# A change to a kernel

A Trainium2 kernel in Tile. Each change is traced through the code before it is run; then its result is given, and at the end why.

## The inputs

From the reference program:

~~~python
kernel_name = 'mk_conv_seq_d4_conv_nchw512_2cd87b'
~~~

The reference program's inputs, by name, type and shape:

~~~text
x: float32 [4, 512, 32, 32]
L0_conv_Wp: float32 [1536, 512]
L0_conv_bp: float32 [1536]
L0_conv_Wo: float32 [512, 512]
L0_conv_bo: float32 [512]
L1_conv_wq: float32 [64, 512]
L1_conv_bq: float32 [64]
L1_conv_wk: float32 [64, 512]
L1_conv_bk: float32 [64]
L1_conv_wv: float32 [512, 512]
L1_conv_bv: float32 [512]
L1_conv_gamma: float32 [1]
L2_conv_norm_w: float32 [512]
L2_conv_w_qkv: float32 [1536, 512]
L2_conv_b_qkv: float32 [1536]
L2_conv_w_proj: float32 [512, 512]
L2_conv_b_proj: float32 [512]
L3_conv_norm_w: float32 [512]
L3_conv_norm_b: float32 [512]
L3_conv_qkv_w: float32 [1536, 512]
L3_conv_qkv_b: float32 [1536]
L3_conv_proj_w: float32 [512, 512]
L3_conv_proj_b: float32 [512]
~~~

## The kernel

This version passes the check below. Parts that the changes do not touch are left out, as marked.

~~~python
# ... lines 1 to 3 stand in the diff
import concourse.bass as bass
import concourse.tile as tile
from concourse import mybir
from concourse._compat import with_exitstack
from concourse.bass_utils import run_bass_kernel_spmd
from concourse.masks import make_identity
F32 = mybir.dt.float32
AF = mybir.ActivationFunctionType
ALU = mybir.AluOpType
AX = mybir.AxisListType
P = 128
B = 4
C = 512
S = 1024
NC = C // P
NT = S // P
TB = 512
NTB = S // TB
QT = TB // P
M = 64
GROUP = 16
LIMIT = 1e18
COLS = [
    ("bqkv0", 12),
    ("bo0", 4),
    ("nw2", 4),
    ("bqkv2", 12),
    ("bo2", 4),
    ("nw3", 4),
    ("nb3", 4),
    ("bqkv3", 12),
    ("bo3", 4),
]
COL = {}
for _name, _n in COLS:
    COL[_name] = sum(n for _, n in COLS[: len(COL)])
NCOLS = sum(n for _, n in COLS)
@with_exitstack
def general_path(ctx: ExitStack, tc: tile.TileContext, d: dict, out: bass.AP):
    nc = tc.nc
    const = ctx.enter_context(tc.tile_pool(name="const", bufs=1))
    xpool = ctx.enter_context(tc.tile_pool(name="xpool", bufs=1))
    wpool = ctx.enter_context(tc.tile_pool(name="wpool", bufs=1))
    work = ctx.enter_context(tc.tile_pool(name="work", bufs=1))
    small = ctx.enter_context(tc.tile_pool(name="small", bufs=4))
    PSUM = bass.MemoryType.PSUM
    ps_acc = ctx.enter_context(tc.tile_pool(name="ps_acc", bufs=2, space=PSUM))
    ps_sc = ctx.enter_context(tc.tile_pool(name="ps_sc", bufs=2, space=PSUM))
    ps_tr = ctx.enter_context(tc.tile_pool(name="ps_tr", bufs=2, space=PSUM))
    def acc_tile():
        return ps_acc.tile([P, TB], F32, tag="acc", name="acc")
    def load_wqkv(src, split=False):
        t = wpool.tile([P, NC, 3 * C], F32, tag="wqkv", name="wqkv")
        v = src.rearrange("(c p) o -> p c o", p=P)
        if split:
            return t, v
        nc.sync.dma_start(t, v)
        return t
    def load_wo(src):
        t = wpool.tile([P, NC, C], F32, tag="wo", name="wo")
        nc.sync.dma_start(t, src.rearrange("(c p) o -> p c o", p=P))
        return t
    xs = [xpool.tile([P, NC, S], F32, tag=f"x{b}", name=f"x{b}") for b in range(B)]
    xin = d["x"].rearrange("b (c p) s -> b p c s", p=P)
    xout = out.rearrange("b (c p) s -> b p c s", p=P)
    cols = const.tile([P, NCOLS], F32, name="cols")
    nc.sync.dma_start(cols, d["cols"])
    wqkv, wview = load_wqkv(d["wqkv0"], split=True)
# ... lines 72 to 74 left out
    wo = load_wo(d["wo0"])
    for b in range(1, B):
        nc.sync.dma_start(xs[b], xin[b])
    wqk1 = work.tile([P, NC, 2 * M], F32, tag="xn", bufs=2, name="wqk1")
    nc.sync.dma_start(wqk1, d["wqk1"].rearrange("(c p) o -> p c o", p=P))
    wv1 = work.tile([P, NC, C], F32, tag="xn", bufs=2, name="wv1")
    nc.sync.dma_start(wv1, d["wv1"].rearrange("(c p) o -> p c o", p=P))
    bq1 = const.tile([M, 1], F32, name="bq1")
    nc.sync.dma_start(bq1, d["bq1"])
    bk1 = const.tile([P, M], F32, name="bk1")
    nc.sync.dma_start(bk1, d["bk1"].partition_broadcast(P))
    gamma = const.tile([P, 1], F32, name="gamma")
    nc.sync.dma_start(gamma, d["gamma"].partition_broadcast(P))
    ident = const.tile([P, P], F32, name="ident")
    make_identity(nc, ident)
    ones = const.tile([P, P], F32, name="ones")
# ... lines 91 to 93 left out
    gmat = const.tile([P, P // GROUP, GROUP], F32, name="gmat")
# ... lines 95 to 103 left out
    def col(name, c, p0=0, p1=P):
        return cols[p0:p1, COL[name] + c : COL[name] + c + 1]
# ... lines 106 to 109 left out
        for tb in range(NTB):
# ... lines 111 to 140 left out
        nk = max(1, hd // P)
        x = xs[b]
        items = [(qb, h, t) for qb in range(NTB) for h in range(heads) for t in range(QT)]
        probs, pts, ots = {}, {}, {}
# ... lines 145 to 152 left out
            ps = ps_sc.tile([P, S], F32, tag="sc", name="sc")
# ... lines 154 to 174 left out
                    work.tile([P, NT // 2, TB], F32, tag="pt", bufs=3, name="pt") for _ in range(2)
# ... lines 176 to 189 left out
                ots[qb] = work.tile([P, NC, TB], F32, tag="ot", name="ot")
# ... lines 191 to 204 left out
        def project_out(qb):
            ot = ots.pop(qb)
            for o in range(NC):
                ps = acc_tile()
                for c in range(NC):
                    nc.tensor.matmul(
                        ps, lhsT=wo[:, c, bass.ts(o, P)], rhs=ot[:, c, :],
                        start=(c == 0), stop=(c == NC - 1),
                    )
                xv = x[:, o, bass.ts(qb, TB)]
                nc.vector.scalar_tensor_tensor(xv, ps, col(bo, o), xv, ALU.add, ALU.add)
                if last:
                    nc.sync.dma_start(xout[b, :, o, bass.ts(qb, TB)], xv)
# ... lines 218 to 234 left out
    def attention_layer(wqkv, wo, bias, bo, heads, norm=None, after_qkv=None, last=False):
        scale = float(C // heads) ** -0.5
        steps = NTB * heads * QT
        ready = {}
        def normed(b, tb):
            ready[b, tb] = norm(b, tb)
        if norm is not None:
            for tb in range(NTB):
                normed(0, tb)
        for b in range(B):
            if norm is None:
                src = lambda tb: xs[b][:, :, bass.ts(tb, TB)]
            else:
                src = lambda tb: ready.pop((b, tb))
            q, k, v = project_qkv(wqkv, bias, scale, src)
            hooks = {}
            if norm is not None and b + 1 < B:
                for tb in range(NTB):
                    hooks[steps // 2 + tb * steps // 4] = lambda tb=tb: normed(b + 1, tb)
            if b == B - 1 and after_qkv is not None:
                after_qkv()
            attention(b, q, k, v, heads, bias, wo, bo, hooks, last)
    attention_layer(wqkv, wo, "bqkv0", "bo0", heads=8)
    wqkv = load_wqkv(d["wqkv2"])
    wo = load_wo(d["wo2"])
    bv1 = work.tile([P, C], F32, tag="pr", bufs=2, name="bv1")
    nc.sync.dma_start(bv1, d["bv1"].partition_broadcast(P))
    def softplus(z, e, u, l):
        nc.vector.scalar_tensor_tensor(e, z, -1.0, z, ALU.mult, ALU.min)
        nc.scalar.activation(e, e, AF.Exp)
        nc.vector.tensor_scalar(u, e, 1.0, None, ALU.add)
        nc.scalar.activation(l, u, AF.Ln)
        nc.vector.scalar_tensor_tensor(u, u, 1.0, e, ALU.subtract, ALU.subtract)
        nc.vector.tensor_tensor(l, l, u, ALU.subtract)
        nc.vector.scalar_tensor_tensor(z, z, 0.0, l, ALU.max, ALU.add)
    def linear_attention(b):
        x = xs[b]
        qbuf = work.tile([P, NC, S], F32, tag="q", name="qbuf")
        qf = qbuf[:M, 0, :]
        for tb in range(NTB):
# ... lines 275 to 282 left out
        kbuf = work.tile([P, 4, NT, M], F32, tag="k", name="kbuf")
        kf = kbuf[:, 0]
        ps = acc_tile()
# ... lines 286 to 303 left out
        gate = small.tile([P, NC], F32, tag="gate", name="gate")
        gsum = small.tile([P, NC], F32, tag="gsum", name="gsum")
# ... lines 306 to 309 left out
        kv = work.tile([M, C], F32, tag="pt", bufs=3, name="kv")
        ps = acc_tile()
# ... lines 312 to 316 left out
        ksum = small.tile([M, M], F32, tag="ksum", bufs=2, name="ksum")
        ps = acc_tile()
# ... lines 319 to 323 left out
        for tb in range(NTB):
# ... lines 325 to 327 left out
            rd = work.tile([M, TB], F32, tag="pt", bufs=3, name="rd")
            nc.vector.reciprocal(rd, ps[:M, :])
            nc.vector.tensor_tensor(qv, qv, rd, ALU.mult)
            for o in range(NC):
                ps = acc_tile()
                nc.tensor.matmul(ps, lhsT=kv[:, bass.ts(o, P)], rhs=qv, start=True, stop=True)
                xv = x[:, o, bass.ts(tb, TB)]
# ... lines 335 to 339 left out
    def layer_norm(b, tb):
        x = xs[b][:, :, bass.ts(tb, TB)]
        xn = work.tile([P, NC, TB], F32, tag="xn", bufs=2, name="ln")
        mean = acc_tile()
        for c in range(NC):
            nc.tensor.matmul(mean, lhsT=ones, rhs=x[:, c, :], start=(c == 0), stop=(c == NC - 1))
        for c in range(NC):
            nc.vector.scalar_tensor_tensor(
                xn[:, c, :], mean, -1.0 / C, x[:, c, :], ALU.mult, ALU.add
            )
        var = acc_tile()
        for c in range(NC):
            sq = work.tile([P, TB], F32, tag="sq", bufs=2, name="sq")
            nc.scalar.activation(sq, xn[:, c, :], AF.Square)
            nc.tensor.matmul(var, lhsT=ones, rhs=sq, start=(c == 0), stop=(c == NC - 1))
        rstd = work.tile([P, TB], F32, tag="sq", bufs=2, name="rstd")
        nc.scalar.activation(rstd, var, AF.Sqrt, bias=eps, scale=1.0 / C)
        nc.vector.reciprocal(rstd, rstd)
        for c in range(NC):
            nc.vector.scalar_tensor_tensor(
                xn[:, c, :], xn[:, c, :], col("nw2", c), rstd, ALU.mult, ALU.mult
            )
        return xn
    wqkv3 = []
    attention_layer(
        wqkv, wo, "bqkv2", "bo2", heads=1, norm=layer_norm,
        after_qkv=lambda: wqkv3.append(load_wqkv(d["wqkv3"])),
    )
    affine = {}
    def group_norm(b, tb):
        x = xs[b]
        if tb == 0:
            stats = small.tile([P, NC, NTB, nc.vector.BN_STATS_DIM], F32, tag="st", bufs=1, name="st")
            mv = small.tile([P, NC, 2], F32, tag="mv", bufs=1, name="mv")
            for c in range(NC):
                for t in range(NTB):
                    nc.vector.bn_stats(stats[:, c, t, :], x[:, c, bass.ts(t, TB)])
                nc.vector.bn_aggr(mv[:, c, :], stats[:, c, :, :].rearrange("p t s -> p (t s)"))
            g = gmat.rearrange("p a b -> p (a b)")
            ps = acc_tile()
            nc.tensor.matmul(
                ps[:, : 2 * NC], lhsT=g, rhs=mv.rearrange("p c s -> p (c s)"), start=True, stop=True
            )
            gs = small.tile([P, NC, 2], F32, tag="gs", bufs=1, name="gs")
            nc.vector.tensor_copy(gs.rearrange("p c s -> p (c s)"), ps[:, : 2 * NC])
            gm, gv = gs[:, :, 0], gs[:, :, 1]
            dm = small.tile([P, NC], F32, tag="dm", bufs=1, name="dm")
            nc.vector.tensor_tensor(dm, mv[:, :, 0], gm, ALU.subtract)
            nc.vector.tensor_tensor(dm, dm, dm, ALU.mult)
            ps = acc_tile()
            nc.tensor.matmul(ps[:, :NC], lhsT=g, rhs=dm, start=True, stop=True)
            a = small.tile([P, NC], F32, tag="ga", bufs=2, name="ga")
            sh = small.tile([P, NC], F32, tag="gb", bufs=2, name="gb")
            nc.vector.tensor_tensor(a, ps[:, :NC], gv, ALU.add)
            nc.scalar.activation(a, a, AF.Sqrt, bias=eps)
            nc.vector.reciprocal(a, a)
            nc.vector.tensor_tensor(a, a, cols[:, COL["nw3"] : COL["nw3"] + NC], ALU.mult)
            nc.vector.tensor_tensor(sh, gm, a, ALU.mult)
            nc.vector.tensor_tensor(sh, cols[:, COL["nb3"] : COL["nb3"] + NC], sh, ALU.subtract)
            affine[b] = a, sh
        a, sh = affine[b]
        xn = work.tile([P, NC, TB], F32, tag="xn", bufs=2, name="gn")
        for c in range(NC):
            nc.vector.tensor_scalar(
                xn[:, c, :], x[:, c, bass.ts(tb, TB)], a[:, c : c + 1], sh[:, c : c + 1],
                ALU.mult, ALU.add,
            )
        return xn
    wo = load_wo(d["wo3"])
    attention_layer(wqkv3[0], wo, "bqkv3", "bo3", heads=4, norm=group_norm, last=True)
@with_exitstack
def plain_path(ctx: ExitStack, tc: tile.TileContext, d: dict, out: bass.AP, count):
    nc = tc.nc
    const = ctx.enter_context(tc.tile_pool(name="const", bufs=1))
# ... lines 414 to 431 stand in the diff
        nc.sync.dma_start(t, src.rearrange("(c p) o -> p c o", p=P))
        return t
    def load_bv(src):
        t = wpool.tile([P, C], F32, tag="bv", name="bv")
        nc.sync.dma_start(t, src.partition_broadcast(P))
        return t
    xs = [xpool.tile([P, NC, S], F32, tag=f"x{b}", name=f"x{b}") for b in range(B)]
    xin = d["x"].rearrange("b (c p) s -> b p c s", p=P)
# ... lines 440 to 469 stand in the diff
        out=gmat, in_=gmat, pattern=[[-GROUP, P // GROUP], [0, GROUP]],
        compare_op=ALU.is_ge, fill=0.0, base=0, channel_multiplier=1,
    )
    nc.gpsimd.affine_select(
        out=gmat, in_=gmat, pattern=[[GROUP, P // GROUP], [0, GROUP]],
        compare_op=ALU.is_ge, fill=0.0, base=GROUP - 1, channel_multiplier=-1,
# ... lines 476 to 487 stand in the diff
        v = work.tile([P, NT, C], F32, tag="v", name="v")
        for tb in range(NTB):
# ... lines 490 to 500 stand in the diff
                    )
                else:
# ... lines 503 to 520 stand in the diff
        x = xs[b]
        groups = NC // nk
        nsteps = NT if pair else NT // 2
        steps = [
            (qb, g, i) for qb in range(NTB) for g in range(groups) for i in range(nsteps)
        ]
# ... lines 527 to 547 stand in the diff
                nc.vector.tensor_tensor(acc, acc, pt, ALU.add)
            if i == nsteps - 1 and not pair:
                nc.vector.tensor_tensor(acc[:, 0, :], acc[:, 0, :], acc[:, 1, :], ALU.add)
        def values(n):
            qb, g, i = steps[n]
            pt = pts.pop(n)
            if i == 0:
                outs[qb, g] = [acc_tile() for _ in range(nk)]
            for s in range(2):
                j = i if pair else 2 * i + s
                first, final = j == 0, j == NT - 1
                for m, ps in enumerate(outs[qb, g]):
                    c0 = (g * nk + m) * P
                    if pair:
                        ps = ps[s * hd : (s + 1) * hd, :]
                        lhsT = v[:, j, c0 + s * hd : c0 + (s + 1) * hd]
                    else:
                        lhsT = v[:, j, c0 : c0 + P]
# ... lines 566 to 572 stand in the diff
                        ps[s * hd : (s + 1) * hd, :], lhsT=ones[:, :hd], rhs=acc[:, s, :],
                        start=True, stop=True,
# ... lines 575 to 602 stand in the diff
                    nc.sync.dma_start(xout[b, :, o, bass.ts(qb, TB)], xv)
        per = 2 if pair else 1
        parts = []
        for m in range(0, len(steps) + 2, per):
            for n in range(m, m + per):
                if n < len(steps):
                    scores(n)
            for n in range(m, m + per):
                if n >= 2:
# ... lines 612 to 658 stand in the diff
        nc.vector.tensor_scalar(u, e, 1.0, None, ALU.add)
        nc.scalar.activation(l, u, AF.Ln)
        nc.vector.scalar_tensor_tensor(u, u, 1.0, e, ALU.subtract, ALU.subtract)
        nc.vector.tensor_tensor(l, l, u, ALU.subtract)
# ... lines 663 to 768 stand in the diff
            mv = small.tile([P, NC, 2], F32, tag="mv", bufs=1, name="mv")
            for c in range(NC):
# ... lines 771 to 816 stand in the diff
    flag = ctx.enter_context(tc.tile_pool(name="flag", bufs=1))
    count = flag.tile([1, 1], mybir.dt.int32, name="count")
    plain_path(tc, d, out, count)
    good = nc.values_load(count, min_val=0, max_val=P)
    with tc.If(good < P):
        general_path(tc, d, out)
def kernel(**inputs):
    f = {n: np.asarray(a) for n, a in inputs.items()}
    t = lambda a: np.ascontiguousarray(a.T)
    by_part = lambda a: a.reshape(8, 3, 64, -1).transpose(1, 0, 2, 3).reshape(1536, -1)
    vectors = [
# ... lines 828 to 830 left out
        f["L2_conv_b_qkv"],
# ... lines 832 to 837 left out
    arrays = {
        "x": np.ascontiguousarray(f["x"].reshape(B, C, S)),
        "cols": t(np.concatenate(vectors).reshape(NCOLS, P)),
        "wqkv0": t(by_part(f["L0_conv_Wp"])),
        "wo0": t(f["L0_conv_Wo"]),
        "wqk1": t(np.concatenate([f["L1_conv_wq"], f["L1_conv_wk"]])),
        "wv1": t(f["L1_conv_wv"]),
        "bq1": np.ascontiguousarray(f["L1_conv_bq"].reshape(M, 1)),
        "bk1": np.ascontiguousarray(f["L1_conv_bk"]),
        "bv1": np.ascontiguousarray(f["L1_conv_bv"]),
        "gamma": np.ascontiguousarray(f["L1_conv_gamma"]),
        "wqkv2": t(f["L2_conv_w_qkv"]),
# ... lines 850 to 857 stand in the diff
    d = {
        n: nc.dram_tensor(f"in_{n}", a.shape, mybir.dt.from_np(a.dtype), kind="ExternalInput").ap()
        for n, a in arrays.items()
    }
    out = nc.dram_tensor("out_0", (B, C, S), F32, kind="ExternalOutput").ap()
    with tile.TileContext(nc) as tc:
        conv_seq(tc, d, out)
    r = run_bass_kernel_spmd(nc, [{f"in_{n}": a for n, a in arrays.items()}], core_ids=[0])
    return np.asarray(r.results[0]["out_0"]).reshape(B, C, 32, 32)
~~~

## The check

Each version is built for the chip and then run in the instruction-level simulator with its race detector on. The run must end, and the outputs must be finite and agree with the reference within bounds. A version can fail by a data race, a semaphore race, a deadlock, NaN or inf, wrong values, a read of memory that it has not written, or a refusal by the build. The simulator fills memory that was never written with NaN and refuses most reads of bytes that still belong to an earlier tile. Tile gives a tile its slot at its first write; tiles of one tag take their slots in the order in which the code first writes them, while other ready work may be reordered; a deadlock over slots is found when the kernel is built.

## Change 1, to the kernel above

~~~diff
--- before.py
+++ after.py
@@ -1,3 +1,4 @@
+import itertools
 from contextlib import ExitStack
 import numpy as np
 import concourse.bacc as bacc
@@ -414,18 +415,25 @@
     xpool = ctx.enter_context(tc.tile_pool(name="xpool", bufs=1))
     wpool = ctx.enter_context(tc.tile_pool(name="wpool", bufs=1))
     work = ctx.enter_context(tc.tile_pool(name="work", bufs=1))
-    small = ctx.enter_context(tc.tile_pool(name="small", bufs=4))
+    small = ctx.enter_context(tc.tile_pool(name="small", bufs=2))
     PSUM = bass.MemoryType.PSUM
     ps_acc = ctx.enter_context(tc.tile_pool(name="ps_acc", bufs=4, space=PSUM))
     ps_sc = ctx.enter_context(tc.tile_pool(name="ps_sc", bufs=2, space=PSUM))
     def acc_tile():
         return ps_acc.tile([P, TB], F32, tag="acc", name="acc")
-    def load_wqkv(src, split=False):
+    def two_tile(name):
+        return ps_sc.tile([P, 2, TB], F32, tag="sc", name=name)
+    def row_tile(name):
+        return work.tile([P, TB], F32, tag="row", bufs=3, name=name)
+    def pt_tile(name):
+        return work.tile([P, 2, TB], F32, tag="pt", bufs=4, name=name)
+    def sum_tile(name):
+        return work.tile([P, 2, TB], F32, tag="sum", bufs=2, name=name)
+    def chunks_tile(tag, name, bufs=1):
+        return work.tile([P, NC, TB], F32, tag=tag, bufs=bufs, name=name)
+    def load_wqkv(src):
         t = wpool.tile([P, NC, 3 * C], F32, tag="wqkv", name="wqkv")
-        v = src.rearrange("(c p) o -> p c o", p=P)
-        if split:
-            return t, v
-        nc.sync.dma_start(t, v)
+        nc.sync.dma_start(t, src.rearrange("(c p) o -> p c o", p=P))
         return t
     def load_wo(src):
         t = wpool.tile([P, NC, C], F32, tag="wo", name="wo")
@@ -440,30 +448,37 @@
     xout = out.rearrange("b (c p) s -> b p c s", p=P)
     cols = const.tile([P, NCOLS], F32, name="cols")
     nc.sync.dma_start(cols, d["cols"])
-    wqkv, wview = load_wqkv(d["wqkv0"], split=True)
+    wqkv0 = wpool.tile([P, NC, 3 * C], F32, tag="wqkv", name="wqkv")
+    wview = d["wqkv0"].rearrange("(c p) o -> p c o", p=P)
     for c in range(NC):
         nc.sync.dma_start(xs[0][:, c, :], xin[0, :, c, :])
-        nc.sync.dma_start(wqkv[:, c, :], wview[:, c, :])
-    bv = load_bv(d["bv0"])
-    wo = load_wo(d["wo0"])
+        nc.sync.dma_start(wqkv0[:, c, :], wview[:, c, :])
+    bv0 = load_bv(d["bv0"])
+    wo0 = load_wo(d["wo0"])
     for b in range(1, B):
         nc.sync.dma_start(xs[b], xin[b])
-    wqk1 = work.tile([P, NC, 2 * M], F32, tag="xn", bufs=2, name="wqk1")
+    wv1 = chunks_tile("xn", "wv1", 2)
+    nc.sync.dma_start(wv1, d["wv1"].rearrange("(c p) o -> p c o", p=P))
+    block1 = chunks_tile("xn", "block1", 2)
+    wqk1 = block1[:, 0, :].rearrange("p (c o) -> p c o", c=NC)
     nc.sync.dma_start(wqk1, d["wqk1"].rearrange("(c p) o -> p c o", p=P))
-    wv1 = work.tile([P, NC, C], F32, tag="xn", bufs=2, name="wv1")
-    nc.sync.dma_start(wv1, d["wv1"].rearrange("(c p) o -> p c o", p=P))
-    bq1 = const.tile([M, 1], F32, name="bq1")
-    nc.sync.dma_start(bq1, d["bq1"])
-    bk1 = const.tile([P, M], F32, name="bk1")
-    nc.sync.dma_start(bk1, d["bk1"].partition_broadcast(P))
+    feat = block1[:, 1:3, :].rearrange("p a s -> p (a s)")
+    kv = block1[:M, 3, :]
+    bv1 = const.tile([M, C], F32, name="bv1")
+    nc.sync.dma_start(bv1, d["bv1"].partition_broadcast(M))
+    bqk1 = const.tile([P, 1], F32, name="bqk1")
+    nc.sync.dma_start(bqk1, d["bqk1"])
     gamma = const.tile([P, 1], F32, name="gamma")
     nc.sync.dma_start(gamma, d["gamma"].partition_broadcast(P))
+    ident = const.tile([P, P], F32, name="ident")
+    make_identity(nc, ident)
     ones = const.tile([P, P], F32, name="ones")
     nc.vector.memset(ones, 1.0)
     eps = const.tile([P, 1], F32, name="eps")
     nc.vector.memset(eps, 1e-5)
-    top = const.tile([P, TB], F32, name="top")
-    nc.vector.memset(top, 0.0)
+    UNITS = B * NTB * (NC + 1 + NC)
+    tops = const.tile([P, 2, UNITS], F32, name="tops")
+    unit = itertools.count()
     gmat = const.tile([P, P // GROUP, GROUP], F32, name="gmat")
     nc.vector.memset(gmat, 1.0 / GROUP)
     nc.gpsimd.affine_select(
@@ -476,12 +491,24 @@
     )
     def col(name, c, p0=0, p1=P):
         return cols[p0:p1, COL[name] + c : COL[name] + c + 1]
-    later = []
+    def product(ps, lhs, rhs):
+        for c in range(NC):
+            nc.tensor.matmul(ps, lhsT=lhs(c), rhs=rhs(c), start=(c == 0), stop=(c == NC - 1))
+    later, pieces = [], []
     def tick():
         for item in later:
             item[0] -= 1
         while later and later[0][0] <= 0:
             later.pop(0)[1]()
+    def slot():
+        tick()
+        if pieces:
+            pieces.pop(0)()
+    def flush():
+        while later:
+            later.pop(0)[1]()
+        while pieces:
+            pieces.pop(0)()
     def project_qkv(wqkv, bv, bias, scale, src):
         q = work.tile([P, NC, S], F32, tag="q", name="q")
         k = work.tile([P, NC, S], F32, tag="k", name="k")
@@ -490,11 +517,7 @@
             xb = src(tb)
             for o in range(2 * NC):
                 ps = acc_tile()
-                for c in range(NC):
-                    nc.tensor.matmul(
-                        ps, lhsT=wqkv[:, c, bass.ts(o, P)], rhs=xb[:, c, :],
-                        start=(c == 0), stop=(c == NC - 1),
-                    )
+                product(ps, lambda c: wqkv[:, c, bass.ts(o, P)], lambda c: xb[:, c, :])
                 if o < NC:
                     nc.vector.tensor_scalar(
                         q[:, o, bass.ts(tb, TB)], ps, col(bias, o), scale, ALU.add, ALU.mult
@@ -503,18 +526,16 @@
                     nc.scalar.activation(
                         k[:, o - NC, bass.ts(tb, TB)], ps, AF.Identity, bias=col(bias, o)
                     )
-                tick()
+                slot()
             for t in range(QT):
                 ps = acc_tile()
-                for c in range(NC):
-                    nc.tensor.matmul(
-                        ps, lhsT=xb[:, c, bass.ts(t, P)], rhs=wqkv[:, c, 2 * C : 3 * C],
-                        start=(c == 0), stop=(c == NC - 1),
-                    )
+                product(
+                    ps, lambda c: xb[:, c, bass.ts(t, P)], lambda c: wqkv[:, c, 2 * C : 3 * C]
+                )
                 nc.vector.tensor_tensor(v[:, tb * QT + t, :], ps, bv, ALU.add)
-                tick()
+                slot()
         return q, k, v
-    def attention(b, q, k, v, heads, wo, bo, hooks, last):
+    def attention(b, q, key, v, heads, wo, bo, hooks={}, last=False):
         hd = C // heads
         nk = max(1, hd // P)
         pair = hd < P
@@ -527,21 +548,21 @@
         pts, accs, outs, ots = {}, {}, {}, {}
         def scores(n):
             qb, g, i = steps[n]
-            ps = ps_sc.tile([P, 2, TB], F32, tag="sc", name="sc")
+            ps = two_tile("sc")
             for s in range(2):
                 p0, p1 = (s * hd, (s + 1) * hd) if pair else (0, P)
                 j = i if pair else 2 * i + s
                 for m in range(nk):
                     c = g * nk + m
                     nc.tensor.matmul(
-                        ps[:, s, :], lhsT=k[p0:p1, c, bass.ts(j, P)],
-                        rhs=q[p0:p1, c, bass.ts(qb, TB)], start=(m == 0), stop=(m == nk - 1),
-                    )
-            pt = work.tile([P, 2, TB], F32, tag="pt", bufs=4, name="pt")
+                        ps[:, s, :], lhsT=key(c, j)[p0:p1, :], rhs=q[p0:p1, c, bass.ts(qb, TB)],
+                        start=(m == 0), stop=(m == nk - 1),
+                    )
+            pt = pt_tile("pt")
             nc.scalar.activation(pt, ps, AF.Exp)
             pts[n] = pt
             if i == 1:
-                accs[qb, g] = acc = work.tile([P, 2, TB], F32, tag="sum", bufs=2, name="sum")
+                accs[qb, g] = acc = sum_tile("sum")
                 nc.vector.tensor_tensor(acc, pts[n - 1], pt, ALU.add)
             elif i > 1:
                 acc = accs[qb, g]
@@ -566,7 +587,7 @@
                     nc.tensor.matmul(ps, lhsT=lhsT, rhs=pt[:, s, :], start=first, stop=final)
         def normalise(qb, g):
             acc = accs.pop((qb, g))
-            ps = ps_sc.tile([P, 2, TB], F32, tag="sc", name="rowsum")[:, 0, :]
+            ps = acc_tile() if groups > 1 else two_tile("rowsum")[:, 0, :]
             if pair:
                 for s in range(2):
                     nc.tensor.matmul(
@@ -575,28 +596,29 @@
                     )
             else:
                 nc.tensor.matmul(ps, lhsT=ones, rhs=acc[:, 0, :], start=True, stop=True)
-            rd = work.tile([P, TB], F32, tag="sq", bufs=3, name="rd")
+            rd = row_tile("rd")
             nc.vector.reciprocal(rd, ps)
-            nc.vector.tensor_tensor(top, top, ps, ALU.max)
-            if g == 0:
-                ots[qb] = work.tile([P, NC, TB], F32, tag="ot", name="ot")
-            for m, o in enumerate(outs.pop((qb, g))):
-                nc.vector.tensor_tensor(ots[qb][:, g * nk + m, :], o, rd, ALU.mult)
-            nc.vector.tensor_tensor(top, top, rd, ALU.max)
+            n = next(unit)
+            if wo is None:
+                for m, o in enumerate(outs.pop((qb, g))):
+                    t = row_tile("t")
+                    nc.vector.tensor_tensor(t, o, rd, ALU.mult)
+                    xv = x[:, m, bass.ts(qb, TB)]
+                    nc.vector.scalar_tensor_tensor(
+                        xv, t, bo[:, m : m + 1], xv, ALU.add, ALU.add
+                    )
+            else:
+                if g == 0:
+                    ots[qb] = chunks_tile("ot", "ot")
+                for m, o in enumerate(outs.pop((qb, g))):
+                    nc.vector.tensor_tensor(ots[qb][:, g * nk + m, :], o, rd, ALU.mult)
+            nc.vector.tensor_reduce(tops[:, 0, n : n + 1], ps, AX.X, ALU.max)
+            nc.vector.tensor_reduce(tops[:, 1, n : n + 1], rd, AX.X, ALU.max)
         def project_out(qb):
             ot = ots.pop(qb)
             for o in range(NC):
-                if groups > 1:
-                    ps = acc_tile()
-                else:
-                    if o % 2 == 0:
-                        two = ps_sc.tile([P, 2, TB], F32, tag="sc", name="proj")
-                    ps = two[:, o % 2, :]
-                for c in range(NC):
-                    nc.tensor.matmul(
-                        ps, lhsT=wo[:, c, bass.ts(o, P)], rhs=ot[:, c, :],
-                        start=(c == 0), stop=(c == NC - 1),
-                    )
+                ps = acc_tile()
+                product(ps, lambda c: wo[:, c, bass.ts(o, P)], lambda c: ot[:, c, :])
                 xv = x[:, o, bass.ts(qb, TB)]
                 nc.vector.scalar_tensor_tensor(xv, ps, col(bo, o), xv, ALU.add, ALU.add)
                 if last:
@@ -612,47 +634,18 @@
                     values(n - 2)
                     qb, g, i = steps[n - 2]
                     tick()
-                    if i == nsteps - 1:
+                    if i == nsteps - 1 and groups == 1:
+                        normalise(qb, g)
+                    elif i == nsteps - 1:
                         later.append([1, lambda qb=qb, g=g: normalise(qb, g)])
                         if g == groups - 1:
-                            later.append([3, lambda qb=qb: project_out(qb)])
-                while parts:
-                    parts.pop()()
-                if n in hooks and (rest := hooks[n]()):
-                    parts.append(rest)
-    def flush():
-        while later:
-            later.pop(0)[1]()
-    def attention_layer(wqkv, wo, bv, bias, bo, heads, norm=None, after_qkv=None, last=False):
-        scale = float(C // heads) ** -0.5
-        nsteps = NTB * min(heads, NC) * (NT if heads > NC else NT // 2)
-        ready = {}
-        def normed(b, tb):
-            ready[b, tb], rest = norm(b, tb)
-            return rest
-        if norm is not None:
-            for rest in [normed(0, tb) for tb in range(NTB)]:
-                if rest:
-                    rest()
-        for b in range(B):
-            if norm is None:
-                src = lambda tb: xs[b][:, :, bass.ts(tb, TB)]
-            else:
-                src = lambda tb: ready.pop((b, tb))
-            q, k, v = project_qkv(wqkv, bv, bias, scale, src)
-            flush()
-            hooks = {}
-            if norm is not None and b + 1 < B:
-                for tb in range(NTB):
-                    hooks[nsteps // 2 + tb * nsteps // 4] = lambda tb=tb: normed(b + 1, tb)
-            if b == B - 1 and after_qkv is not None:
-                after_qkv()
-            attention(b, q, k, v, heads, wo, bo, hooks, last)
-        flush()
-    attention_layer(wqkv, wo, bv, "bqkv0", "bo0", heads=8)
-    wqkv = load_wqkv(d["wqkv2"])
-    wo = load_wo(d["wo2"])
-    bv1 = load_bv(d["bv1"])
+                            later.append([2 * per + 1, lambda qb=qb: project_out(qb)])
+                if parts:
+                    parts.pop(0)()
+                if n in hooks:
+                    parts.extend(hooks[n]())
+        while parts:
+            parts.pop(0)()
     def softplus(z, e, u, l):
         nc.vector.scalar_tensor_tensor(e, z, -1.0, z, ALU.mult, ALU.min)
         nc.scalar.activation(e, e, AF.Exp)
@@ -663,106 +656,158 @@
         nc.vector.scalar_tensor_tensor(z, z, 0.0, l, ALU.max, ALU.add)
     def linear_attention(b):
         x = xs[b]
-        qbuf = work.tile([P, NC, S], F32, tag="q", name="qbuf")
-        qf = qbuf[:M, 0, :]
-        for tb in range(NTB):
-            ps = acc_tile()
+        t = {}
+        flat = lambda tile: tile.rearrange("p a s -> p (a s)")
+        def features(tb):
+            if tb == 0:
+                t["ps"] = two_tile("feat")
+            product(
+                t["ps"][:, tb, :], lambda c: wqk1[:, c, :], lambda c: x[:, c, bass.ts(tb, TB)]
+            )
+            if tb == NTB - 1:
+                nc.scalar.activation(feat, flat(t.pop("ps")), AF.Identity, bias=bqk1)
+                softplus(feat, flat(sum_tile("e")), flat(sum_tile("u")), flat(pt_tile("l")))
+        def gates():
+            gate = t["gate"] = small.tile([P, NC], F32, tag="gate", name="gate")
+            gsum = small.tile([P, NC], F32, tag="gsum", name="gsum")
+            nc.vector.tensor_reduce(gate, x, AX.X, ALU.max)
             for c in range(NC):
+                copy = flat(pt_tile("copy"))
+                nc.scalar.activation(copy, x[:, c, :], AF.Identity, accum_out=gsum[:, c : c + 1])
+            nc.vector.scalar_tensor_tensor(gate, gsum, 1.0 / S, gate, ALU.mult, ALU.add)
+            nc.vector.tensor_scalar(gate, gate, gamma, None, ALU.mult)
+        def transpose_x(i):
+            ps = two_tile("xt")
+            for s in range(2):
+                for c in range(NC):
+                    nc.tensor.transpose(
+                        ps[:, s, bass.ts(c, P)], x[:, c, bass.ts(2 * i + s, P)], ident
+                    )
+            t["xt", i] = pt_tile("xt")
+            if i % 2:
+                nc.vector.tensor_copy(t["xt", i], ps)
+            else:
+                nc.scalar.copy(t["xt", i], ps)
+        def transpose_keys():
+            ps = two_tile("keys")[:, 0, :]
+            for j in range(NT):
+                nc.tensor.transpose(ps[:, bass.ts(j, M)], feat[M:, bass.ts(j, P)], ident[M:, M:])
+            kf = row_tile("kf")
+            nc.scalar.copy(kf, ps)
+            t["kf"] = kf.rearrange("p (t m) -> p t m", m=M)
+            t["part"] = small.tile([P, M], F32, tag="kpart", name="kpart")
+            nc.vector.tensor_reduce(t["part"], kf.rearrange("p (t m) -> p m t", m=M), AX.X, ALU.add)
+        def keys_times_x(i):
+            if i == 0:
+                t["kx"] = acc_tile()
+            xt = t.pop(("xt", i))
+            for s in range(2):
+                j = 2 * i + s
                 nc.tensor.matmul(
-                    ps[:M, :], lhsT=wqk1[:, c, 0:M], rhs=x[:, c, bass.ts(tb, TB)],
-                    start=(c == 0), stop=(c == NC - 1),
-                )
-            nc.scalar.activation(qf[:, bass.ts(tb, TB)], ps[:M, :], AF.Identity, bias=bq1)
-        softplus(qf, qbuf[:M, 1, :], qbuf[:M, 2, :], qbuf[:M, 3, :])
-        kbuf = work.tile([P, 4, NT, M], F32, tag="k", name="kbuf")
-        kf = kbuf[:, 0]
-        ps = acc_tile()
-        for t in range(NT):
+                    t["kx"][:M, :], lhsT=t["kf"][:, j, :], rhs=xt[:, s, :],
+                    start=(j == 0), stop=(j == NT - 1),
+                )
+            if i == NT // 2 - 1:
+                kx = sum_tile("kx")[:M, 0, :]
+                nc.scalar.copy(kx, t["kx"][:M, :])
+                t["kx"] = kx
+        def sum_keys():
+            ps = two_tile("ksum")[:M, 0, :M]
+            nc.tensor.matmul(ps, lhsT=t["part"], rhs=ones[:, :M], start=True, stop=True)
+            t["ksum"] = small.tile([M, M], F32, tag="ksum", name="ksum")
+            nc.vector.tensor_scalar(t["ksum"], ps, 1e-6, None, ALU.add)
+            t["kcol"] = small.tile([M, 1], F32, tag="kcol", name="kcol")
+            nc.vector.tensor_copy(t["kcol"], ps[:, :1])
+        def divide_queries():
+            ps = two_tile("denom")
+            for tb in range(NTB):
+                nc.tensor.matmul(
+                    ps[:M, tb, :], lhsT=t["ksum"], rhs=feat[:M, bass.ts(tb, TB)],
+                    start=True, stop=True,
+                )
+            for tb in range(NTB):
+                qv = feat[:M, bass.ts(tb, TB)]
+                rd = row_tile("rdq")[:M, :]
+                nc.vector.reciprocal(rd, ps[:M, tb, :])
+                nc.vector.tensor_tensor(qv, qv, rd, ALU.mult)
+        def transpose_kx():
+            ps = two_tile("kxt")[:, 0, : NC * M]
             for c in range(NC):
+                nc.tensor.transpose(
+                    ps[:, bass.ts(c, M)], t["kx"][:, bass.ts(c, P)], ident[:M, :M]
+                )
+            t["kxt"] = small.tile([P, NC, M], F32, tag="kxt", bufs=1, name="kxt")
+            nc.scalar.copy(t["kxt"].rearrange("p c m -> p (c m)"), ps)
+        def keys_times_values():
+            ps = two_tile("kv")[:M, 0, :]
+            product(ps, lambda c: t["kxt"][:, c, :], lambda c: wv1[:, c, :])
+            nc.vector.scalar_tensor_tensor(kv, bv1, t["kcol"], ps, ALU.mult, ALU.add)
+        def update(tb, half):
+            ps = two_tile("upd")
+            for s in range(2):
                 nc.tensor.matmul(
-                    ps[:, bass.ts(t, M)], lhsT=x[:, c, bass.ts(t, P)], rhs=wqk1[:, c, M : 2 * M],
-                    start=(c == 0), stop=(c == NC - 1),
-                )
-        for t in range(NT):
-            nc.vector.tensor_tensor(kf[:, t, :], ps[:, bass.ts(t, M)], bk1, ALU.add)
-        softplus(kf, kbuf[:, 1], kbuf[:, 2], kbuf[:, 3])
-        v = work.tile([P, NT, C], F32, tag="v", name="v1")
-        for t in range(NT):
-            ps = acc_tile()
-            for c in range(NC):
-                nc.tensor.matmul(
-                    ps, lhsT=x[:, c, bass.ts(t, P)], rhs=wv1[:, c, :],
-                    start=(c == 0), stop=(c == NC - 1),
-                )
-            nc.vector.tensor_tensor(v[:, t, :], ps, bv1, ALU.add)
-        gate = small.tile([P, NC], F32, tag="gate", name="gate")
-        gsum = small.tile([P, NC], F32, tag="gsum", name="gsum")
-        nc.vector.tensor_reduce(gate, x, AX.X, ALU.max)
-        nc.vector.tensor_reduce(gsum, x, AX.X, ALU.add)
-        nc.vector.scalar_tensor_tensor(gate, gsum, 1.0 / S, gate, ALU.mult, ALU.add)
-        nc.vector.tensor_scalar(gate, gate, gamma, None, ALU.mult)
-        kv = work.tile([M, C], F32, tag="ot", name="kv")
-        ps = acc_tile()
-        for t in range(NT):
-            nc.tensor.matmul(
-                ps[:M, :], lhsT=kf[:, t, :], rhs=v[:, t, :], start=(t == 0), stop=(t == NT - 1)
-            )
-        nc.scalar.copy(kv, ps[:M, :])
-        ksum = small.tile([M, M], F32, tag="ksum", bufs=2, name="ksum")
-        ps = acc_tile()
-        for t in range(NT):
-            nc.tensor.matmul(
-                ps[:M, :M], lhsT=kf[:, t, :], rhs=ones[:, :M], start=(t == 0), stop=(t == NT - 1)
-            )
-        nc.vector.tensor_scalar(ksum, ps[:M, :M], 1e-6, None, ALU.add)
-        for tb in range(NTB):
-            qv = qf[:, bass.ts(tb, TB)]
-            ps = acc_tile()
-            nc.tensor.matmul(ps[:M, :], lhsT=ksum, rhs=qv, start=True, stop=True)
-            rd = work.tile([M, TB], F32, tag="sq", bufs=3, name="rd")
-            nc.vector.reciprocal(rd, ps[:M, :])
-            nc.vector.tensor_tensor(qv, qv, rd, ALU.mult)
-            for o in range(NC):
-                ps = acc_tile()
-                nc.tensor.matmul(ps, lhsT=kv[:, bass.ts(o, P)], rhs=qv, start=True, stop=True)
+                    ps[:, s, :], lhsT=kv[:, bass.ts(2 * half + s, P)],
+                    rhs=feat[:M, bass.ts(tb, TB)], start=True, stop=True,
+                )
+            for s in range(2):
+                o = 2 * half + s
                 xv = x[:, o, bass.ts(tb, TB)]
                 nc.vector.scalar_tensor_tensor(
-                    xv, ps, gate[:, o : o + 1], xv, ALU.mult, ALU.add
-                )
-    for b in range(B):
-        linear_attention(b)
-    def layer_norm(b, tb):
+                    xv, ps[:, s, :], t["gate"][:, o : o + 1], xv, ALU.mult, ALU.add
+                )
+        def both(*fs):
+            return lambda: [f() for f in fs]
+        return [
+            lambda: features(0),
+            lambda: features(1),
+            lambda: transpose_x(0),
+            lambda: transpose_x(1),
+            lambda: transpose_x(2),
+            gates,
+            transpose_keys,
+            lambda: transpose_x(3),
+            both(lambda: keys_times_x(0), lambda: keys_times_x(1)),
+            both(sum_keys, lambda: keys_times_x(2)),
+            both(divide_queries, lambda: keys_times_x(3)),
+            transpose_kx,
+            keys_times_values,
+            *[lambda tb=tb, h=h: update(tb, h) for tb in range(NTB) for h in range(2)],
+        ]
+    def layer_norm(b, tb, xn):
         x = xs[b][:, :, bass.ts(tb, TB)]
-        xn = work.tile([P, NC, TB], F32, tag="xn", bufs=2, name="ln")
-        ps = ps_sc.tile([P, 2, TB], F32, tag="sc", name="lnsums")
-        mean, var = ps[:, 0, :], ps[:, 1, :]
-        for c in range(NC):
-            nc.tensor.matmul(mean, lhsT=ones, rhs=x[:, c, :], start=(c == 0), stop=(c == NC - 1))
-        for c in range(NC):
-            nc.vector.scalar_tensor_tensor(
-                xn[:, c, :], mean, -1.0 / C, x[:, c, :], ALU.mult, ALU.add
-            )
-        def rest():
+        t = {}
+        def center():
+            s = row_tile("s")
+            nc.vector.tensor_tensor(s, x[:, 0, :], x[:, 1, :], ALU.add)
+            for c in range(2, NC):
+                nc.vector.tensor_tensor(s, s, x[:, c, :], ALU.add)
+            t["ps"] = two_tile("lnsums")
+            mean = t["ps"][:, 0, :]
+            nc.tensor.matmul(mean, lhsT=ones, rhs=s, start=True, stop=True)
             for c in range(NC):
-                sq = work.tile([P, TB], F32, tag="sq", bufs=3, name="sq")
+                nc.vector.scalar_tensor_tensor(
+                    xn[:, c, :], mean, -1.0 / C, x[:, c, :], ALU.mult, ALU.add
+                )
+            for c in range(NC):
+                sq = row_tile("sq")
                 nc.scalar.activation(sq, xn[:, c, :], AF.Square)
-                nc.tensor.matmul(var, lhsT=ones, rhs=sq, start=(c == 0), stop=(c == NC - 1))
-            rstd = work.tile([P, TB], F32, tag="sq", bufs=3, name="rstd")
+                if c == 0:
+                    t["sq"] = sq
+                else:
+                    nc.vector.tensor_tensor(t["sq"], t["sq"], sq, ALU.add)
+        def scale():
+            var = t["ps"][:, 1, :]
+            nc.tensor.matmul(var, lhsT=ones, rhs=t["sq"], start=True, stop=True)
+            rstd = row_tile("rstd")
             nc.scalar.activation(rstd, var, AF.Sqrt, bias=eps, scale=1.0 / C)
             nc.vector.reciprocal(rstd, rstd)
             for c in range(NC):
                 nc.vector.scalar_tensor_tensor(
                     xn[:, c, :], xn[:, c, :], col("nw2", c), rstd, ALU.mult, ALU.mult
                 )
-        return xn, rest
-    bv = load_bv(d["bv2"])
-    wqkv3 = []
-    attention_layer(
-        wqkv, wo, bv, "bqkv2", "bo2", heads=1, norm=layer_norm,
-        after_qkv=lambda: wqkv3.append(load_wqkv(d["wqkv3"])),
-    )
+        return [center, scale]
     affine = {}
-    def group_norm(b, tb):
+    def group_norm(b, tb, xn):
         x = xs[b]
         if tb == 0:
             stats = small.tile([P, NC, NTB, nc.vector.BN_STATS_DIM], F32, tag="st", bufs=1, name="st")
@@ -771,46 +816,155 @@
                 for t in range(NTB):
                     nc.vector.bn_stats(stats[:, c, t, :], x[:, c, bass.ts(t, TB)])
                 nc.vector.bn_aggr(mv[:, c, :], stats[:, c, :, :].rearrange("p t s -> p (t s)"))
-            g = gmat.rearrange("p a b -> p (a b)")
-            ps = acc_tile()
+        g = gmat.rearrange("p a b -> p (a b)")
+        t = {}
+        def means():
+            ps = two_tile("gmean")[:, 0, : 2 * NC]
             nc.tensor.matmul(
-                ps[:, : 2 * NC], lhsT=g, rhs=mv.rearrange("p c s -> p (c s)"), start=True, stop=True
+                ps, lhsT=g, rhs=mv.rearrange("p c s -> p (c s)"), start=True, stop=True
             )
-            gs = small.tile([P, NC, 2], F32, tag="gs", bufs=1, name="gs")
-            nc.vector.tensor_copy(gs.rearrange("p c s -> p (c s)"), ps[:, : 2 * NC])
-            gm, gv = gs[:, :, 0], gs[:, :, 1]
-            dm = small.tile([P, NC], F32, tag="dm", bufs=1, name="dm")
-            nc.vector.tensor_tensor(dm, mv[:, :, 0], gm, ALU.subtract)
+            gs = t["gs"] = small.tile([P, NC, 2], F32, tag="gs", bufs=1, name="gs")
+            nc.vector.tensor_copy(gs.rearrange("p c s -> p (c s)"), ps)
+            dm = t["dm"] = small.tile([P, NC], F32, tag="dm", bufs=1, name="dm")
+            nc.vector.tensor_tensor(dm, mv[:, :, 0], gs[:, :, 0], ALU.subtract)
             nc.vector.tensor_tensor(dm, dm, dm, ALU.mult)
-            ps = acc_tile()
-            nc.tensor.matmul(ps[:, :NC], lhsT=g, rhs=dm, start=True, stop=True)
-            a = small.tile([P, NC], F32, tag="ga", bufs=2, name="ga")
-            sh = small.tile([P, NC], F32, tag="gb", bufs=2, name="gb")
-            nc.vector.tensor_tensor(a, ps[:, :NC], gv, ALU.add)
+        def variances():
+            gm, gv = t["gs"][:, :, 0], t["gs"][:, :, 1]
+            ps = two_tile("gvar")[:, 0, :NC]
+            nc.tensor.matmul(ps, lhsT=g, rhs=t["dm"], start=True, stop=True)
+            a = small.tile([P, NC], F32, tag="ga", name="ga")
+            sh = small.tile([P, NC], F32, tag="gb", name="gb")
+            nc.vector.tensor_tensor(a, ps, gv, ALU.add)
             nc.scalar.activation(a, a, AF.Sqrt, bias=eps)
             nc.vector.reciprocal(a, a)
             nc.vector.tensor_tensor(a, a, cols[:, COL["nw3"] : COL["nw3"] + NC], ALU.mult)
             nc.vector.tensor_tensor(sh, gm, a, ALU.mult)
             nc.vector.tensor_tensor(sh, cols[:, COL["nb3"] : COL["nb3"] + NC], sh, ALU.subtract)
             affine[b] = a, sh
-        a, sh = affine[b]
-        xn = work.tile([P, NC, TB], F32, tag="xn", bufs=2, name="gn")
-        for c in range(NC):
-            nc.vector.tensor_scalar(
-                xn[:, c, :], x[:, c, bass.ts(tb, TB)], a[:, c : c + 1], sh[:, c : c + 1],
-                ALU.mult, ALU.add,
+        def scale():
+            a, sh = affine[b]
+            for c in range(NC):
+                nc.vector.tensor_scalar(
+                    xn[:, c, :], x[:, c, bass.ts(tb, TB)], a[:, c : c + 1], sh[:, c : c + 1],
+                    ALU.mult, ALU.add,
+                )
+        return [means, variances, scale] if tb == 0 else [scale]
+    with tc.manual_schedule(engines={mybir.EngineType.PE}):
+        for b in range(B):
+            if b > 0:
+                pieces.extend([lambda: None] * 5 + linear_attention(b - 1))
+            q, k, v = project_qkv(
+                wqkv0, bv0, "bqkv0", 64.0**-0.5, lambda tb: xs[b][:, :, bass.ts(tb, TB)]
             )
-        return xn, None
-    wo = load_wo(d["wo3"])
-    bv = load_bv(d["bv3"])
-    attention_layer(wqkv3[0], wo, bv, "bqkv3", "bo3", heads=4, norm=group_norm, last=True)
-    ok = const.tile([P, TB], F32, name="ok")
-    nc.vector.tensor_scalar(ok, top, LIMIT, None, ALU.is_le)
-    row = const.tile([P, 1], F32, name="row")
-    nc.vector.tensor_reduce(row, ok, AX.X, ALU.min)
-    ps = acc_tile()
-    nc.tensor.matmul(ps[:1, :1], lhsT=row, rhs=ones[:, :1], start=True, stop=True)
-    nc.vector.tensor_copy(count, ps[:1, :1])
+            flush()
+            attention(b, q, lambda c, j: k[:, c, bass.ts(j, P)], v, 8, wo0, "bo0")
+        w2 = wpool.tile([P, 3 * NC, C], F32, tag="wqkv", name="w2")
+        nc.sync.dma_start(w2, d["w2"].rearrange("(c p) o -> p c o", p=P))
+        flush()
+        wo2 = load_wo(d["wo2"])
+        def normed_tiles(b):
+            if b % 2 == 0:
+                t = work.tile([P, NTB, NC, TB], F32, tag="k", name="ln")
+                return [t[:, tb, :, :] for tb in range(NTB)]
+            return [chunks_tile("xn", "ln", 2) for _ in range(NTB)]
+        xn = normed_tiles(0)
+        norms = [layer_norm(0, tb, xn[tb]) for tb in range(NTB)]
+        lin = linear_attention(B - 1)
+        norms[0][0]()
+        pieces.extend([lin[0], lin[1], norms[0][1], norms[1][0], lin[2], norms[1][1], *lin[3:]])
+        gq = chunks_tile("ot", "gq")
+        hv = w2[:, :NC, :]
+        for dst, left, right in ((gq, 0, w2[:, NC : 2 * NC, :]), (hv, 2 * NC, wo2)):
+            for o in range(NC):
+                ps = acc_tile()
+                product(
+                    ps, lambda c: w2[:, left + c, bass.ts(o, P)], lambda c: right[:, c, :]
+                )
+                nc.scalar.copy(dst[:, o, :], ps)
+                slot()
+            if dst is gq:
+                ps = acc_tile()
+                for o in range(NC):
+                    product(
+                        ps[:, o : o + 1], lambda c: w2[:, NC + c, bass.ts(o, P)],
+                        lambda c: col("bqkv2", c),
+                    )
+                    product(
+                        ps[:, NC + o : NC + o + 1], lambda c: wo2[:, c, bass.ts(o, P)],
+                        lambda c: col("bqkv2", 2 * NC + c),
+                    )
+                uq = const.tile([P, NC], F32, name="uq")
+                nc.vector.tensor_scalar(uq, ps[:, :NC], float(C) ** -0.5, None, ALU.mult)
+                bo2 = const.tile([P, NC], F32, name="bo2")
+                nc.vector.tensor_tensor(
+                    bo2, ps[:, NC : 2 * NC], cols[:, COL["bo2"] : COL["bo2"] + NC], ALU.add
+                )
+        wo3 = load_wo(d["wo3"])
+        bv3 = load_bv(d["bv3"])
+        for b in range(B):
+            q = work.tile([P, NC, S], F32, tag="q", name="q")
+            v = work.tile([P, NT, C], F32, tag="v", name="v")
+            for tb in range(NTB):
+                for o in range(NC):
+                    if b > 0 and tb == 0 and o < 2:
+                        two = two_tile("first") if o == 0 else two
+                        ps = two[:, o, :]
+                    else:
+                        ps = acc_tile()
+                    product(ps, lambda c: gq[:, c, bass.ts(o, P)], lambda c: xn[tb][:, c, :])
+                    nc.scalar.activation(
+                        q[:, o, bass.ts(tb, TB)], ps, AF.Identity, bias=uq[:, o : o + 1],
+                        scale=float(C) ** -0.5,
+                    )
+                    slot()
+                for t in range(QT):
+                    ps = acc_tile()
+                    product(ps, lambda c: xn[tb][:, c, bass.ts(t, P)], lambda c: hv[:, c, :])
+                    nc.vector.tensor_copy(v[:, tb * QT + t, :], ps)
+                    slot()
+            flush()
+            hooks = {}
+            if b + 1 < B:
+                after = normed_tiles(b + 1)
+                for tb in range(NTB):
+                    hooks[2 + 2 * tb] = lambda tb=tb: layer_norm(b + 1, tb, after[tb])
+            else:
+                wqkv3 = load_wqkv(d["wqkv3"])
+                first = chunks_tile("ot", "gn")
+                hooks[1] = lambda: group_norm(0, 0, first)
+            attention(
+                b, q, lambda c, j: xn[j // QT][:, c, bass.ts(j % QT, P)], v, 1, None, bo2, hooks
+            )
+            if b + 1 < B:
+                xn = after
+        def group_normed(b, tb, ready):
+            ready[tb] = chunks_tile("xn", "gn", 2)
+            return group_norm(b, tb, ready[tb])
+        ready = {0: first}
+        for part in group_normed(0, 1, ready):
+            part()
+        for b in range(B):
+            q, k, v = project_qkv(wqkv3, bv3, "bqkv3", 128.0**-0.5, lambda tb: ready[tb])
+            flush()
+            hooks = {}
+            if b + 1 < B:
+                ready = {}
+                for tb in range(NTB):
+                    hooks[NT + tb * NT] = (
+                        lambda tb=tb, ready=ready: group_normed(b + 1, tb, ready)
+                    )
+            attention(
+                b, q, lambda c, j: k[:, c, bass.ts(j, P)], v, 4, wo3, "bo3", hooks, True
+            )
+        flush()
+        assert next(unit) == UNITS
+        ok = const.tile([P, 2 * UNITS], F32, name="ok")
+        nc.vector.tensor_scalar(ok, tops.rearrange("p a n -> p (a n)"), LIMIT, None, ALU.is_le)
+        row = const.tile([P, 1], F32, name="row")
+        nc.vector.tensor_reduce(row, ok, AX.X, ALU.min)
+        ps = acc_tile()
+        nc.tensor.matmul(ps[:1, :1], lhsT=row, rhs=ones[:, :1], start=True, stop=True)
+        nc.vector.tensor_copy(count, ps[:1, :1])
 @with_exitstack
 def conv_seq(ctx: ExitStack, tc: tile.TileContext, d: dict, out: bass.AP):
     nc = tc.nc
@@ -850,8 +1004,11 @@
         "wo2": t(f["L2_conv_w_proj"]),
         "wqkv3": t(f["L3_conv_qkv_w"]),
         "wo3": t(f["L3_conv_proj_w"]),
+        "bqk1": np.ascontiguousarray(
+            np.concatenate([f["L1_conv_bq"], f["L1_conv_bk"]]).reshape(2 * M, 1)
+        ),
         "bv0": np.ascontiguousarray(by_part(f["L0_conv_bp"]).ravel()[2 * C :]),
-        "bv2": np.ascontiguousarray(f["L2_conv_b_qkv"][2 * C :]),
+        "w2": np.ascontiguousarray(f["L2_conv_w_qkv"]),
         "bv3": np.ascontiguousarray(f["L3_conv_qkv_b"][2 * C :]),
     }
     nc = bacc.Bacc("TRN2", target_bir_lowering=False, num_devices=1)
~~~

### Trace

1. Hunks in order.
- `import itertools`.
- Pools and helpers: `small` bufs 4→2; helpers for the tags sc, row (3 slots, replacing sq), pt, sum and xn/ot.
- Loads: `block1` (tag xn) is carved into `wqk1`, `feat` and `kv`; new `bv1 [M, C]`, `bqk1`, `ident`, `tops [P, 2, UNITS]`.
- `product`, `slot`, `flush` and the list `pieces`.
- `attention`: takes a `key` function, rowsum moves to acc when `groups > 1`, and there is a `wo is None` path.
- `linear_attention` and both norms become lists of closures.
- The layers are written out under `tc.manual_schedule(engines={PE})`; layer 2 uses the fused weights `gq` and `hv` held in `w2`/ot.
- Host: `bqk1` and `w2` are added, `bv2` is dropped.

2. SBUF per partition, each small tile rounded to 32 B.
- xs: 4·16384 = 65536. wpool: 24576+8192+2048 = 34816.
- work: q, k, v 49152; row 6144; pt 16384; sum 8192; xn 16384; ot 8192; total 104448.
- const: cols 256 (60 columns), bv1 2048, bqk1 32, gamma 32, ident 512, ones 512, eps 32, tops 576, gmat 512, uq 32, bo2 32, ok 576, row 32 = 5184.
- small: gate 64, gsum 64, kpart 512, ksum 512, kcol 64, kxt 1024, st 192 (six stats words), mv, gs and dm 96, ga and gb 128 = 2656. flag: 32.
- Sum: 212672. The Trainium skill's SBUF page gives about 208 KiB usable, 212992 B. It fits, tightly. `general_path` opens its pools after these close. PSUM is 4 + 2·2 = 8 banks.

3. Does `tops` get every column? UNITS = 4·2·(4+1+4) = 72. Layer 0 normalises 2·4 per batch (pairs, groups 4), layer 2 normalises 2, layer 3 normalises 8: 18·4 = 72. Each call writes `tops[:, 0, n]` and `tops[:, 1, n]` on 128 partitions, so the final `tensor_scalar` reads only written bytes, and the assert holds.

4. Do linear-attention pieces run before x is final? After attention(b-1), `later` holds normalise at 1 and project_out at 2·2+1 = 5. `slot()` ticks first: slot 1 normalises, slot 5 projects, and the five `lambda: None` occupy slots 1 to 5. `features(0)` falls in slot 6. The list has 17 pieces, 22 in all, against 2·(8+4) = 24 slots, and `flush()` follows. x is updated first.

5. Data inside the pieces.
- `features`: `wqk1[:, c, :]` gives 128 outputs, q on partitions 0–63 and k on 64–127; `bqk1` is the same concatenation. Both banks are written before `flat(ps)` is read at tb = 1.
- `transpose_keys` takes `feat[M:, ...]` with `ident[M:, M:]`, both starting at partition 64; eight 64-column outputs fill 512.
- `kx` accumulates j = 0..7 with matching `kf[:, j, :]` and `xt[:, s, :]`.
- `kv = bv1*kcol + kx·wv` equals kfᵀ(xᵀwv + bv), with `kcol` taken before 1e-6 is added. It has one PSUM input, and its SBUF operands start at partition 0.
- Several transposes share a bank, but nothing accumulates there, so clearing bits costs nothing by the skill's PSUM page.

6. Slots in the pieces, with PE fixed to program order. Could a tile wait on a release that comes later in the code?
- pt: xt 0, 1 and 2 hold three; `gates` copies rotate through the fourth; then xt 3 takes it. `l` was released after softplus.
- sum: the last `acc` ends at slot 1; e and u take both slots at slot 7; kx comes later.
- row: kf plus one rdq.
- acc: kx, one projection, and at most a pending output.
- sc: `feat` spans two slots while projections use acc.
No tag exceeds its count.

7. The mixed phase for b = 3: `norms[0][0]()` holds `lnsums`, then lin[0] and lin[1] hold `feat`: two sc slots. norms[0][1] releases the first. norms[1][0] plus lin[2] make two again, released by norms[1][1]. In row, `t["sq"]` plus a second `sq` or `rstd` stay within 3. Of 20 pieces, 8 run during the weight products, so both norms are finished before batch 0 reads `xn`; the rest run in its projections and flush before `normed_tiles(1)` takes the xn slots of `wv1` and `block1`.

8. Fused weights. `w2` keeps [out, in] rows. `gq[a, b]` = Σ Wq[out, a]·Wk[out, b], so the q product gives WkᵀWq·xn, plus `uq` = scale·Wkᵀbq. The dropped term q·bk is constant across keys and cancels in softmax. `hv` = WvᵀWoᵀ, and `bo2` = Wo·bv + bo, correct as weights sum to 1. `hv` overwrites `w2[:, :NC]` only after the `gq` products read Wq, a dependency Tile tracks. The `uq` columns share a bank, but each group finishes before the next start, and data survives the bit clear.

9. Layer 2 attention: steps = 8. hooks[2] gives center at m=3 and scale at m=4; hooks[4] gives m=5 and m=6. Normalise runs at m=5 and m=9. At m=4, sc holds `lnsums` and one score tile; at m=5, the score, the rowsum and then `lnsums` succeed each other. The four acc tiles of qb 0 are read by `normalise` at m=5, before values(4) at m=6 writes four more. sum holds two from scores(5) until that normalise. No cycle appears.

10. Normalised tiles: even batches use tag k, odd ones xn twice. Batch 2's `ln` is first written in attention(1), after attention(0) last read the old k tile; batch 3 likewise follows batch 1. `first` takes ot only after the last `gq` read. `group_norm(0, 0)` runs at b = 3, when xs[0] is final. For tb = 1 the unbound `mv` is reached only from `means`, which is not returned.

11. Layer 3: steps = 32, hooks at 8 and 16; `ready` is bound as a default. ot: project_out fires after 3 ticks and the next qb's g = 0 normalise two steps after it, so the one slot rotates. `wqkv3`, `wo3` and `bv3` load after the last reads of `w2`, `wo2` and `bv0`.

12. Weighing. No certain fault was found. The residual risks are the tight SBUF margin and the fixed PE order over two sc slots. The riskiest new access is `lnsums` held across pieces, closed by `pieces.extend([lin[0], lin[1], norms[0][1], norms[1][0], lin[2], norms[1][1], *lin[3:]])`, which never leaves three sc tiles alive. The forecast is a pass.

Verdict before the run: it passes the check (chance of passing: 82 in 100).

### Result

The version passed the check. It also gave the right result on a Trainium2 chip.

## Why change 1 passed

A near version deadlocked:

~~~text
DeadlockException: Deadlock detected!
Tile wqkv_5187 (needed by I-5188, InstDMACopy from kernel.py::436) is waiting for a slot of tag 'wqkv' (without tag= or offset=, a tile's tag is its name) of pool 'wpool' (bufs=1); all of that tag's slots are held by w2_3667.
Tile acc_4280 (needed by I-4284, InstMatmult from kernel.py::587) is waiting for a slot of tag 'acc' (without tag= or offset=, a tile's tag is its name) of pool 'ps_acc' (bufs=4); all of that tag's slots are held by acc_4137, acc_4138, acc_4139, acc_4140.
If the tiles on a line above must be live at the same time, raise bufs= for their tag or give some of them another tag.
  line 1018, in kernel: with tile.TileContext(nc) as tc:
~~~

From that version to this one:

~~~diff
--- before.py
+++ after.py
@@ -635,12 +635,14 @@
                     qb, g, i = steps[n - 2]
                     tick()
-                    if i == nsteps - 1:
+                    if i == nsteps - 1 and groups == 1:
+                        normalise(qb, g)
+                    elif i == nsteps - 1:
                         later.append([1, lambda qb=qb, g=g: normalise(qb, g)])
-                        if g == groups - 1 and wo is not None:
+                        if g == groups - 1:
                             later.append([2 * per + 1, lambda qb=qb: project_out(qb)])
-                while parts:
+                if parts:
                     parts.pop(0)()
                 if n in hooks:
-                    parts.extend(hooks[n]() or [])
+                    parts.extend(hooks[n]())
         while parts:
             parts.pop(0)()
~~~

The tightest place is layer 2 attention. There `heads` is 1, so `groups` is 1 and `nk` is 4, and one query block fills all four `acc` slots. `nsteps` is 4: `values(3)` ends block 0 at m=5, and `values(4)` at m=6 begins with `outs[qb, g] = [acc_tile() for _ in range(nk)]`.

The line that holds is `if i == nsteps - 1 and groups == 1:` with `normalise(qb, g)`: the rowsum matmul and the vector reads of the four tiles are written at m=5, before m=6 asks for four more.

The near version deferred `normalise` by one tick for every layer. `tick()` runs after `values(n - 2)`, so the matmuls of `values(4)` stood ahead of the rowsum matmul on a PE queue kept in program order by `tc.manual_schedule(engines={mybir.EngineType.PE})`. They wait for slots whose release needs `rd`, which needs that later matmul.

The message agrees: `acc_4280`, needed by an InstMatmult, waits while `acc_4137` to `acc_4140` hold all four slots; its line, `kernel.py::587`, is the matmul in `values` (the hunk that starts at `+587` opens with it), and four consecutive `acc` tiles come only from layer 2's `outs` list, so the waiting call is `values(4)`. `wqkv_5187` waiting on `w2_3667` is likely downstream, since `hv` in `w2` is still to be read. The slot rule comes from the message, the order from the code.

The trace in hindsight. The forecast was right. Step 9 decided it: "The four acc tiles of qb 0 are read by `normalise` at m=5, before values(4) at m=6 writes four more", which is the order the near version lacked. Step 12 ranks `lnsums` above it, though the near run failed on acc. Recounted: 212672 B against about 208 KiB fits tightly; 72 units; 17 pieces plus 5 make 22 of 24 slots; 20 mixed pieces. Step 2's "six stats words" rests on `BN_STATS_DIM`, which is not printed. The result settles the doubts about space and about the fixed PE order over two sc slots; the chip's right result is separate evidence for that run.

To carry over. When PE order is fixed by hand and one block of outputs fills every slot of a PSUM tag, check that the matmuls needed to release those slots are written before the first matmul of the next block, counting deferred calls tick by tick.
